# A change to a kernel

A Trainium2 kernel in raw Bass. Each change is traced through the code before it is run; then its result is given, and at the end why.

## The inputs

From the reference program:

~~~python
kernel_name = 'mk_gnn_resnorm_d2_gnn_r8_f70c3b'
~~~

The reference program's inputs, by name, type and shape:

~~~text
x: float32 [1250, 512]
src: int32 [21250]
dst: int32 [21250]
node_vec1: float32 [1250, 1]
L0_gnn_W1: float32 [512, 1024]
L0_gnn_b1: float32 [1024]
L0_gnn_W2: float32 [1024, 512]
L0_gnn_b2: float32 [512]
L0_gnn_eps: float32 [1]
L1_gnn_f_w1: float32 [64, 16]
L1_gnn_f_b1: float32 [16]
L1_gnn_f_w2: float32 [16, 16]
L1_gnn_f_b2: float32 [16]
L1_gnn_s1_w: float32 [4, 16, 512]
L1_gnn_s1_b: float32 [4, 512]
L1_gnn_b1_w: float32 [4, 16, 512]
L1_gnn_b1_b: float32 [4, 512]
L1_gnn_wq: float32 [4, 512, 512]
L1_gnn_bq: float32 [4, 512]
L1_gnn_wk: float32 [4, 512, 512]
L1_gnn_bk: float32 [4, 512]
L1_gnn_wv: float32 [4, 512, 512]
L1_gnn_bv: float32 [4, 512]
L1_gnn_wo: float32 [4, 512, 512]
L1_gnn_bo: float32 [4, 512]
L1_gnn_s2_w: float32 [4, 16, 512]
L1_gnn_s2_b: float32 [4, 512]
L1_gnn_b2_w: float32 [4, 16, 512]
L1_gnn_b2_b: float32 [4, 512]
L1_gnn_m_w1: float32 [4, 512, 512]
L1_gnn_m_b1: float32 [4, 512]
L1_gnn_m_w2: float32 [4, 512, 512]
L1_gnn_m_b2: float32 [4, 512]
~~~

## The kernel

This version passes the check below. Parts that the changes do not touch are left out, as marked.

~~~python
from contextlib import ExitStack
import numpy as np
import concourse.bass as bass
from concourse import mybir
ALU = mybir.AluOpType
ACT = mybir.ActivationFunctionType
AX = mybir.AxisListType
F32 = mybir.dt.float32
F32R = mybir.dt.float32r
BF16 = mybir.dt.bfloat16
F16 = mybir.dt.float16
I32 = mybir.dt.int32
P = 128
N = 1250
D = 512
E = 21250
H1 = 1024
L = 4
H = 4
KD = D // P
NT = -(-N // P)
NP = NT * P
ET = 125
NE = E // ET
BATCH = 2
NEP = 2 * NE + 4
NOTHING = -1e30
LOWEST = -1e29
EPS = 1e-5
BANK = 512
ROUND = 12582912.0
TWO_PI = (6.28125, 0.0019353071693331003, 1.0253131677018246e-11)
GROUPS = [(0, 512), (512, 512), (1024, N - 1024)]
TILES_OF = [range(0, 4), range(4, 8), range(8, NT)]
NG = NT // 2
UNITS = [(g, h, s) for g in range(NG) for h in range(H) for s in range(2)]
def rows(t):
    return min(P, N - t * P)
BOTH, DVE, SCALAR = ("act", "dve"), ("dve",), ("act",)
def l0_jobs():
    jobs = [("XT", t, 0, SCALAR) for t in range(NT)]
    jobs += [("NB", m, g, DVE) for g in range(3) for m in range(KD)]
    jobs += [("H", m, g, SCALAR) for g in range(3) for m in range(H1 // P)]
    jobs += [("Y", t, 0, DVE) for t in range(NT)]
    return jobs
def wo_m1_jobs():
    jobs = []
    for i in range(NT + 2):
        if i < NT:
            jobs += [("OS", i, 0, ()), ("WO", i, 0, DVE), ("FS", i, 0, DVE), ("FB", i, 0, DVE)]
        if i == 3:
            jobs.append(("W", "M1", 0, ()))
        if i >= 2:
            jobs.append(("T", i - 2, 0, BOTH))
            for g, tiles in enumerate(TILES_OF):
                if i - 2 == tiles[-1]:
                    jobs += [("M1", m, g, SCALAR) for m in range(KD)]
    at = max(n for n, job in enumerate(jobs) if job[:3] == ("M1", KD - 1, 1)) + 1
    return jobs[:at] + [("W", "M2", 0, ())] + jobs[at:]
def m2_qkv_jobs(m2=True, qkv=True):
    jobs = []
    for i in range(NT + 2):
        if m2 and i < NT:
            jobs.append(("M2", i, 0, DVE))
        if not qkv:
            continue
        if i < NT:
            jobs += [("FS", i, 0, DVE), ("FB", i, 0, DVE)]
        if i == 3:
            jobs.append(("W", "Q", 0, ()))
        if i >= 2:
            jobs.append(("T", i - 2, 0, BOTH))
            for g, tiles in enumerate(TILES_OF):
                if i - 2 == tiles[-1]:
                    jobs += [("Q", m, g, DVE) for m in range(KD)]
    if qkv:
        jobs.append(("W", "K", 0, ()))
        jobs += [("K", m, g, BOTH) for g in range(3) for m in range(KD)]
        at = max(n for n, job in enumerate(jobs) if job[:3] == ("K", KD - 1, 1)) + 1
        jobs = jobs[:at] + [("W", "V", 0, ())] + jobs[at:]
        jobs += [("V", t, 0, DVE) for t in range(NT)]
    return jobs
class Jobs:
    def __init__(self, jobs, before=None):
        n = dict(before.end) if before else {"made": 0, "act": 0, "dve": 0}
        self.jobs, self.products = jobs, []
        self.made, self.read, self.bank, self.last_reader = {}, {}, {}, {}
        for kind, a, b, readers in jobs:
# ... lines 89 to 101 left out
    def __init__(self, made, act, dve, block):
        self.made, self.act, self.dve, self.block = made, act, dve, block
def gnn_kernel(nc, x_in, src, dst, noise, W1, b1, W2, b2, eps0, f_w1, f_b1, f_w2, f_b2, s1_w, s1_b,
# ... lines 105 to 107 left out
    qkv0 = Jobs(m2_qkv_jobs(m2=False), l0)
    wo_m1 = Jobs(wo_m1_jobs())
    m2_qkv = Jobs(m2_qkv_jobs(), wo_m1)
    m2_last = Jobs(m2_qkv_jobs(qkv=False), wo_m1)
    start, per = qkv0.end, m2_qkv.end
    U = len(UNITS)
    GH = NG * H
    def now(i, eng=None):
        v = {k: i * per[k] + start[k] for k in ("made", "act", "dve")}
        if eng is not None:
            v = {k: eng.snap(x_) for k, x_ in v.items()}
        return Now(v["made"], v["act"], v["dve"], i)
    zero_now = Now(0, 0, 0, -1)
    last = now(L - 1)
    W_IN_BLOCK = {"WO": 3, "M1": 4, "M2": 5, "Q": 6, "K": 7, "V": 8}
    def w_index(kind, block):
        return 6 * block + W_IN_BLOCK[kind]
    def w_place(kind):
        return (W_IN_BLOCK[kind] + 1) % 2
    def w_loads(kind, block):
        c = W_IN_BLOCK[kind]
        return 3 * block + ((c + 1) // 2 if c % 2 else c // 2 + 1)
    x_first = nc.dram_tensor("x_first", (NT * P, D), F32, kind="Internal").ap()
    mask_dram = nc.dram_tensor("mask_dram", (NT, P, NP), F32, kind="Internal").ap()
    with ExitStack() as ctx:
        def sb(name, shape, dt=F32):
            return ctx.enter_context(nc.sbuf_tensor(name, shape, dt))
        def sem(name):
            return ctx.enter_context(nc.semaphore(name))
        ident = sb("ident", [P, P])
        ones = sb("ones", [P, P])
        rep = sb("rep", [P, P])
        stat6 = sb("stat6", [P, NT, 6])
        mv = sb("mv", [P, NT, 2])
        rstd = sb("rstd", [P, NT])
        ve = sb("ve", [P, NT])
        half = sb("half", [P, 1])
        small = sb("small", [P, 2, 4])
        edge = sb("edge", [ET, 2, NEP])
        eps1 = sb("eps1", [P, 1])
        table = sb("table", [1, 3, NT], I32)
        col_bias = sb("col_bias", [P, 3, KD])
        l0_bias = sb("l0_bias", [P, H1 // P])
        f_bias = sb("f_bias", [16, 2])
        SLAB = [("x", 20480), ("cond", 5120), ("q", 20480), ("kh", 40960), ("v", 20480), ("yp", 43008),
                ("w", 32768), ("y", 4096), ("film", 4096), ("film_raw", 4096), ("row_bias", 6144)]
        base = -(-nc.sbuf_base // 32) * 32
        sb("slab", [P, sum(n for _, n in SLAB) // 4 + 8])
        offset = {}
        for name, size in SLAB:
            offset[name] = base
            base += size
        def at(part, plus, name, shape, dt=F32):
            return nc.alloc_sbuf_tensor_at(name, shape, dt, offset=offset[part] + plus)
# ... lines 162 to 201 left out
        ps = ctx.enter_context(nc.psum_tensor("ps", [P, 8, BANK], F32))
        ps_flat = ps[:].rearrange("p b c -> p (b c)")
        idx_in, x_in_s, small_in, noise_in = sem("idx_in"), sem("x_loaded"), sem("small_in"), sem("noise_in")
        w1_in, w2_in, b2_in = sem("w1_in"), sem("w2_in"), sem("b2_in")
        consts = sem("consts")
        idx_t, tiles_s = sem("idx_transposed"), sem("edge_tables")
        dv = sem("dve_step")
        hot_ready, hot_used = sem("hot_ready"), sem("hot_used")
        block_counted, counts_out = sem("block_counted"), sem("counts_out")
        cond_mm, cond_dve, cond_act = sem("cond_mm"), sem("cond_dve"), sem("cond_act")
        made = sem("product_made")
        read = {"act": sem("act_read_product"), "dve": sem("dve_read_product")}
        stat_s, mv_ready, rstd_ready, ve_s = sem("stats_made"), sem("mean_var_ready"), sem("rstd_ready"), sem("ve")
        xn_done, biased = sem("normed"), sem("bias_added")
        l0_twice, l0_ready = sem("x_twice"), sem("l0_normed")
        mask_ln, mask_dve, mask_ready, mask_saved = sem("mask_ln"), sem("mask_dve"), sem("mask_ready"), [sem(f"mask_saved_{n}") for n in range(2)]
        mask_in = [sem(f"mask_in_{n}") for n in range(3)]
        padded, tails_clear = sem("padding_cleared"), sem("tails_clear")
        w_in = [sem("w_in_first"), sem("w_in_second")]
        w_high, w_ready = sem("w_high"), sem("w_ready")
        bqk_in, mb1_in, film_in = sem("bq_bk_in"), sem("m_b1_in"), sem("film_in")
        bv_in, bo_in, mb2_in = sem("bv_in"), sem("bo_in"), sem("m_b2_in")
        film_hi, film_ready = sem("film_high"), sem("film_ready")
        q_high, q_ready = sem("q_high"), sem("q_ready")
        o_high, o_ready = sem("o_high"), sem("o_ready")
        h_high, h_ready = sem("h_high"), sem("h_ready")
        scored, masked, negm_s, exp_done = sem("scored"), sem("masked"), sem("neg_max"), sem("exp_done")
        den_s, rep_ready = sem("denominator"), sem("reciprocal_spread")
        turned, pT_out, summed, head_out = sem("turned"), sem("weights_out"), sem("summed"), sem("head_out")
        x1_saved, x1_in, added, y_out, out_s = sem("x1_saved"), sem("x1_in"), sem("x1_added"), sem("y_out"), sem("out_written")
        passed = sem("passed_waits")
        block = ctx.enter_context(nc.Block())
        @block.sync
        def _(sp):
# ... lines 236 to 251 left out
            def load_col(n, b, i, s_):
                sp.dma_start(col_bias[:, n, :], b[i].rearrange("(m p) -> p m", p=P),
                             allow_slow_non_contiguous=True).then_inc(s_, 16)
            def load_row(n, b, i, s_):
                sp.dma_start(row_bias[:, n, :], b[bass.ds(i, 1)].broadcast_to([P, D])).then_inc(s_, 16)
            def load_film(i, sw, sb_, bw, bb):
                for c, (wt, bt) in enumerate(((sw, sb_), (bw, bb))):
                    for r in range(3):
                        sp.dma_start(film_raw[32 * r:32 * r + 16, c * D:(c + 1) * D], wt[i]).then_inc(film_in, 16)
                        sp.dma_start(film_raw[32 * r + 16:32 * r + 17, c * D:(c + 1) * D], bt[bass.ds(i, 1)]).then_inc(film_in, 16)
            def load_w(kind, wt, i):
                p = w_place(kind)
                sp.dma_start(w_raw[:, p, 1, :, :], wt[i].rearrange("(k p) n -> p k n", p=P)).then_inc(w_in[p], 16)
# ... lines 265 to 279 left out
            for t in range(NT):
                sp.wait_ge(l0_ready, t + 1)
                sp.dma_start(x_first[t * P:t * P + rows(t)], x[0:rows(t), t, :]).then_inc(x1_saved, 16)
            sp.wait_ge(made, qkv0.made["Q", KD - 1, 2])
            load_w("V", wv, 0)
            def block_loads(c, more):
# ... lines 286 to 299 left out
                if more:
# ... lines 301 to 306 left out
                    load_film(i + 1, s1_w, s1_b, b1_w, b1_b)
                sp.wait_ge(made, c.made + wo_m1.made["WO", NT - 1, 0])
                load_w("M2", m_w2, i)
                if more:
                    sp.wait_ge(made, c.made + wo_m1.made["M1", KD - 1, 2])
                    load_w("Q", wq, i + 1)
                    sp.wait_ge(biased, i * 2 * NT + 2 * NT)
                    sp.wait_ge(h_ready, (i + 1) * 3 * KD)
                    load_row(2, m_b2, i + 1, mb2_in)
                    load_col(2, m_b1, i + 1, mb1_in)
                    sp.wait_ge(made, c.made + m2_qkv.made["M2", NT - 1, 0])
                    load_w("K", wk, i + 1)
                    sp.wait_ge(made, c.made + m2_qkv.made["Q", KD - 1, 2])
                    load_w("V", wv, i + 1)
            with sp.Fori(0, L - 1) as i:
                block_loads(now(i, sp), True)
            block_loads(last, False)
            sp.wait_ge(made, last.made + m2_last.end["made"])
            sp.wait_ge(x1_saved, 16 * NT)
            sp.dma_start(x1[:, 0:NT - 1, :], x_first[0:(NT - 1) * P].rearrange("(t p) d -> p t d", p=P)).then_inc(x1_in, 16)
            sp.dma_start(x1[0:rows(NT - 1), NT - 1, :], x_first[(NT - 1) * P:N]).then_inc(x1_in, 16)
# ... lines 328 to 330 left out
            sp.wait_ge(out_s, 16 * NT)
        @block.gpsimd
        def _(pool):
            nc.gpsimd.memset(ident[:], 0.0).then_inc(consts, 1)
            nc.gpsimd.memset(ones[:], 1.0).then_inc(consts, 1)
            nc.gpsimd.memset(zero[:], 0.0).then_inc(consts, 1)
            nc.gpsimd.memset(half[:], -0.5).then_inc(consts, 1)
            nc.gpsimd.memset(edge[:], -1.0).then_inc(consts, 1)
            pool.wait_ge(consts, 5)
            nc.gpsimd.affine_select(out=ident[:], in_=ident[:], compare_op=ALU.not_equal, fill=1.0, base=0,
                                    pattern=[[-1, P]], channel_multiplier=1).then_inc(consts, 1)
            nc.gpsimd.iota(iota_n[:], [[1, NP]], base=0, channel_multiplier=0,
                           allow_small_or_imprecise_dtypes=True).then_inc(consts, 1)
            nc.gpsimd.iota(tl_i32[:], [[1, NE]], base=0, channel_multiplier=0).then_inc(consts, 1)
            nc.gpsimd.iota(rep[0:32, 0:1].bitcast(I32), [[0, 1]], base=1, channel_multiplier=1).then_inc(consts, 1)
            def rstd_of(t, n):
                R = rows(t)
                pool.wait_ge(mv_ready, n + 1)
                pool.sem_inc(passed)
                nc.gpsimd.tensor_scalar(ve[0:R, t:t + 1], mv[0:R, t, 1:2], EPS, None, ALU.add).then_inc(ve_s, 1)
                pool.wait_ge(ve_s, n + 1)
                nc.gpsimd.tensor_tensor(rstd[0:R, t:t + 1], ve[0:R, t:t + 1], half[0:R, :], ALU.pow).then_inc(rstd_ready, 1)
            pool.wait_ge(cond_mm, 6)
            nc.gpsimd.memset(film_raw[:], 0.0).then_inc(padded, 1)
            def split_film(n):
                pool.wait_ge(film_in, (n + 1) * 12 * 16)
                pool.sem_inc(passed)
                nc.gpsimd.tensor_copy(film[:], film_raw[:]).then_inc(film_hi, 1)
                pool.wait_ge(film_hi, n + 1)
                nc.gpsimd.tensor_tensor(film[64:96, :], film_raw[64:96, :], film[64:96, :].bitcast(F32),
                                        ALU.subtract).then_inc(film_ready, 1)
                pool.wait_ge(film_ready, n + 1)
            pool.wait_ge(made, l0.made["NB", KD - 1, 2])
            pool.wait_ge(x_in_s, 32)
            pool.wait_ge(b2_in, 16)
            for t in range(NT):
                xt = x[0:rows(t), t, :]
                nc.gpsimd.tensor_tensor(xt, xt, xt, ALU.add).then_inc(l0_twice, 1)
                pool.wait_ge(l0_twice, 2 * t + 1)
                nc.gpsimd.tensor_tensor(xt, xt, row_bias[0:rows(t), 2, :], ALU.add).then_inc(l0_twice, 1)
            split_film(0)
            for t in range(NT):
                rstd_of(t, t)
            def norm(n, bias_row, bias_in, value):
                for t in range(NT + 1):
                    if t < NT:
                        rstd_of(t, (n + 1) * NT + t)
                    if t >= 1:
                        R = rows(t - 1)
                        if t == 1:
                            pool.wait_ge(bias_in, value)
                        pool.wait_ge(xn_done, n * NT + t)
                        nc.gpsimd.tensor_tensor(x[0:R, t - 1, :], x[0:R, t - 1, :], row_bias[0:R, bias_row, :],
                                                ALU.add).then_inc(biased, 1)
            norm(0, 1, bo_in, 16)
            def pool_block(c, more):
                i = c.block
                pool.wait_ge(made, c.made)
                split_film(2 * i + 1)
                norm(2 * i + 1, 2, mb2_in, i * 16 + 16)
                if more:
                    pool.wait_ge(made, c.made + wo_m1.made["FB", NT - 1, 0])
                    split_film(2 * i + 2)
                    norm(2 * i + 2, 1, bo_in, i * 16 + 32)
            with pool.Fori(0, L - 1) as i:
                pool_block(now(i, pool), True)
            pool_block(last, False)
            for t in range(NT):
                rstd_of(t, (2 * L + 1) * NT + t)
        @block.scalar
        def _(act):
# ... lines 402 to 406 left out
            cps = ps_flat[:, 0:NP].rearrange("p (i d) -> p i d", d=P)
            act.sem_inc(counts_out)
            act.wait_ge(cond_mm, 3)
            with act.Fori(0, NT) as j:
                act.wait_ge(block_counted, j + 1)
                nc.scalar.copy(counts[:, :, bass.ds(j * P, P)], cps).then_inc(counts_out, 1)
            for t in range(NT):
                R = rows(t)
# ... lines 415 to 417 left out
            for t in range(NT):
                act.wait_ge(mask_dve, 2 * t + 1)
                nc.scalar.activation(mask_log[:, t % 2, :], mask_log[:, t % 2, :], ACT.Ln).then_inc(mask_ln, 1)
            for kind, a, b, readers in l0.jobs:
                if kind != "H":
                    continue
                if (a, b) == (0, 0):
                    act.wait_ge(mask_ready, NT)
                act.wait_ge(made, l0.made[kind, a, b])
                c0, cn = GROUPS[b]
                nc.scalar.activation(hidden[:, a, c0:c0 + cn], ps[:, l0.bank[kind, a, b], 0:cn], ACT.Relu,
                                     bias=l0_bias[:, a:a + 1]).then_inc(read["act"], 1)
            def products(jl, c):
                for kind, a, b, readers in jl.jobs:
                    if kind == "W":
                        p = w_place(a)
                        n = w_index(a, c.block)
                        act.wait_ge(w_in[p], w_loads(a, c.block) * 16)
                        nc.scalar.copy(w[:, p, 0, :, :], w_raw[:, p, 1, :, :]).then_inc(w_high, 1)
                    elif kind == "OS":
                        R = rows(a)
                        if a == 0:
                            act.wait_ge(head_out, c.block * GH + GH)
                        nc.scalar.copy(yT[:, 0, :, a * P:a * P + R], q[:, :, a * P:a * P + R]).then_inc(o_high, 1)
                    elif "act" in readers:
                        act.wait_ge(made, c.made + jl.made[kind, a, b])
                        bank = ps[:, jl.bank[kind, a, b], :]
                        if kind == "T":
                            R = rows(a)
                            nc.scalar.copy(yT[:, 0, :, a * P:a * P + R],
                                           bank.rearrange("p (k r) -> p k r", r=P)[:, :, 0:R]).then_inc(read["act"], 1)
                        elif kind == "K":
                            c0, cn = GROUPS[b]
                            if (a, b) == (0, 0):
                                act.wait_ge(bqk_in, c.block * 32 + 64)
                            nc.scalar.activation(kh[:, 0, a, c0:c0 + cn], bank[:, 0:cn], ACT.Identity,
                                                 bias=col_bias[:, 1, a:a + 1]).then_inc(read["act"], 1)
                        else:
                            c0, cn = GROUPS[b]
                            n = b * KD + a
                            if n == 0:
                                act.wait_ge(mb1_in, c.block * 16 + 16)
                            if n >= 2:
                                act.wait_ge(h_ready, c.block * 3 * KD + n - 1)
                            nc.scalar.activation(relu_out[:, n % 2, 0:cn], bank[:, 0:cn], ACT.Relu,
                                                 bias=col_bias[:, 2, a:a + 1]).then_inc(read["act"], 1)
                            act.wait_ge(read["act"], c.act + jl.read[(kind, a, b), "act"])
                            nc.scalar.copy(kh[:, 0, a, c0:c0 + cn], relu_out[:, n % 2, 0:cn]).then_inc(h_high, 1)
            def q_part(gh, i):
                g, h = gh // H, gh % H
                wd = rows(2 * g) + rows(2 * g + 1)
                if gh >= 2:
                    act.wait_ge(scored, i * U + 2 * gh - 2)
                nc.scalar.copy(q_parts[:, gh % 2, 0, 0:wd], q[:, h, g * 2 * P:g * 2 * P + wd]).then_inc(q_high, 1)
            def attention(c):
                i = c.block
                def exp(u):
                    g, h, k = UNITS[u]
                    R = rows(2 * g + k)
                    act.wait_ge(negm_s, i * U + u + 1)
                    nc.scalar.activation(s[0:R, u % 2, :], s[0:R, u % 2, :], ACT.Exp, bias=small[0:R, u % 2, 1:2],
                                         accum_out=small[0:R, u % 2, 2:3]).then_inc(exp_done, 1)
                act.wait_ge(made, c.made)
                act.wait_ge(read["dve"], c.dve)
                q_part(0, i)
                q_part(1, i)
                exp(0)
                for u, (g, h, k) in enumerate(UNITS):
                    gh = u // 2
                    if u + 1 < U:
                        exp(u + 1)
                    if k == 1 and gh + 2 < GH:
                        q_part(gh + 2, i)
                    R = rows(2 * g + k)
                    act.wait_ge(turned, i * U + u + 1)
                    if gh >= 2 and k == 0:
                        act.wait_ge(head_out, i * GH + gh - 1)
                    turn = ps_flat[:, 3 * BANK:3 * BANK + (NT + 1) * P].rearrange("p (t r) -> p t r", r=P)
                    nc.scalar.copy(pT[:, gh % 2, :, k * P:k * P + R], turn[:, :, 0:R]).then_inc(pT_out, 1)
                    if u == U // 2:
                        act.wait_ge(w_in[w_place("WO")], w_loads("WO", i) * 16)
                        nc.scalar.copy(w[:, w_place("WO"), 0, :, :], w_raw[:, w_place("WO"), 1, :, :]).then_inc(w_high, 1)
            products(qkv0, zero_now)
            with act.Fori(0, L - 1) as i:
                c = now(i, act)
                attention(c)
                products(wo_m1, c)
                products(m2_qkv, c)
            attention(last)
            products(wo_m1, last)
        @block.vector
        def _(dve):
            step = [0]
            def chain(ins):
                step[0] += 1
                ins.then_inc(dv, 1)
                dve.wait_ge(dv, step[0])
            dve.wait_ge(consts, 9)
            freq = rep[0:32, 1:2]
            chain(nc.vector.tensor_copy(freq, rep[0:32, 0:1].bitcast(I32)))
            chain(nc.vector.tensor_scalar(freq, freq, float(np.float32(2.0 * np.pi / 16)), None, ALU.mult))
            dve.wait_ge(noise_in, 16)
            ph, kk = phase[0:32, 0, :], phase[0:32, 1, :]
            chain(nc.vector.tensor_scalar(ph, ph, freq, None, ALU.mult))
            chain(nc.vector.tensor_scalar(kk, ph, float(1.0 / (2.0 * np.pi)), ROUND, ALU.mult, ALU.add))
            chain(nc.vector.tensor_scalar(kk, kk, ROUND, None, ALU.subtract))
            for part in TWO_PI:
                chain(nc.vector.scalar_tensor_tensor(ph, kk, -part, ph, ALU.mult, ALU.add))
            nc.vector.tensor_scalar(emb[0:32, 0, :], ph, 3.1415925, -3.1415925, ALU.min, ALU.max).then_inc(cond_dve, 1)
            dve.wait_ge(cond_dve, 1)
            chain(nc.vector.scalar_tensor_tensor(kk, emb[0:32, 0, :], -1.0, emb[0:32, 0, :], ALU.mult, ALU.max))
            nc.vector.tensor_scalar(emb[0:32, 1, :], kk, -1.0, float(np.pi / 2), ALU.mult, ALU.add).then_inc(cond_dve, 1)
            dve.wait_ge(idx_in, 64)
            for a in range(2):
# ... lines 532 to 571 left out
            chain(nc.vector.reciprocal(emb[0:16, 1, :], emb[0:16, 1, :]))
            nc.vector.tensor_tensor(emb[0:16, 2, :], emb[0:16, 0, :], emb[0:16, 1, :], ALU.mult).then_inc(cond_dve, 1)
            chain(nc.vector.memset(emb[0:32, 3, :], 1.0))
            dve.wait_ge(cond_mm, 6)
# ... lines 576 to 579 left out
            nc.vector.tensor_tensor(cond[32:64, :], emb[0:32, 3, :], cond[0:32, :].bitcast(F32),
                                    ALU.subtract).then_inc(cond_dve, 1)
            dve.wait_ge(cond_dve, 7)
            chain(nc.vector.tensor_scalar(eps1[:], eps1[:], 1.0, None, ALU.add))
# ... lines 584 to 602 left out
            def stats(t, n):
                R = rows(t)
                nc.vector.bn_stats(stat6[0:R, t, :], x[0:R, t, :]).then_inc(stat_s, 1)
                dve.wait_ge(stat_s, n + 1)
                dve.sem_inc(passed)
                nc.vector.bn_aggr(mv[0:R, t, :], stat6[0:R, t, :]).then_inc(mv_ready, 1)
            def mask_tile(t):
                if t == 0:
                    dve.wait_ge(counts_out, NT + 1)
                if t >= 2:
                    dve.wait_ge(mask_saved[t % 2], 16 * (t // 2))
                nc.vector.tensor_scalar(mask_log[:, t % 2, :], counts[:, t, :], 1.0, None, ALU.max).then_inc(mask_dve, 1)
                nc.vector.tensor_scalar(mask_out[:, t % 2, :], counts[:, t, :], 0.5, NOTHING, ALU.is_lt,
                                        ALU.mult).then_inc(mask_dve, 1)
                dve.wait_ge(mask_dve, 2 * t + 2)
                dve.wait_ge(mask_ln, t + 1)
                nc.vector.tensor_tensor(mask_out[:, t % 2, :], mask_out[:, t % 2, :], mask_log[:, t % 2, :],
                                        ALU.add).then_inc(mask_ready, 1)
            for kind, a, b, readers in l0.jobs:
                if "dve" not in readers:
                    continue
                if kind == "NB":
# ... lines 625 to 631 left out
                    nc.vector.scalar_tensor_tensor(q[:, a, c0:c0 + cn], xT[:, a, c0:c0 + cn], eps1[:, 0:1],
                                                   bank[:, 0:cn], ALU.mult, ALU.add).then_inc(read["dve"], 1)
                else:
                    R = rows(a)
# ... lines 636 to 639 left out
                    dve.wait_ge(read["dve"], l0.read[(kind, a, b), "dve"])
                    stats(a, a)
            for t in range(NT):
                R = rows(t)
                dve.wait_ge(rstd_ready, t + 1)
                nc.vector.tensor_scalar(x[0:R, t, :], x[0:R, t, :], mv[0:R, t, 0:1], rstd[0:R, t:t + 1],
                                        ALU.subtract, ALU.mult).then_inc(l0_ready, 1)
                dve.wait_ge(l0_ready, t + 1)
                stats(t, NT + t)
            nc.vector.memset(kh[:, :, :, N:NP].bitcast(F32), 0.0).then_inc(tails_clear, 1)
            nc.vector.memset(v[:, NT - 1, :], 0.0).then_inc(tails_clear, 1)
            dve.wait_ge(tails_clear, 2)
            dve.wait_ge(x1_saved, 16 * NT)
            def products(jl, c, norm):
                before = norm * NT
                for kind, a, b, readers in jl.jobs:
                    R = rows(a) if kind not in ("Q", "K", "M1", "W") else P
                    if kind == "W":
                        p = w_place(a)
                        n = w_index(a, c.block)
                        dve.wait_ge(w_high, n + 1)
                        nc.vector.tensor_tensor(w[:, p, 1, :, :], w_raw[:, p, 1, :, :], w[:, p, 0, :, :].bitcast(F32),
                                                ALU.subtract).then_inc(w_ready, 1)
                        continue
                    if kind == "OS":
                        dve.wait_ge(o_high, c.block * NT + a + 1)
                        tile = slice(a * P, a * P + R)
                        nc.vector.tensor_tensor(yT[:, 1, :, tile], q[:, :, tile], yT[:, 0, :, tile].bitcast(F32),
                                                ALU.subtract).then_inc(o_ready, 1)
                        continue
                    if kind == "M1":
# ... lines 671 to 673 left out
                        nc.vector.tensor_tensor(kh[:, 1, a, c0:c0 + cn], relu_out[:, n % 2, 0:cn],
                                                kh[:, 0, a, c0:c0 + cn].bitcast(F32), ALU.subtract).then_inc(h_ready, 1)
                        continue
                    if kind == "FS":
# ... lines 678 to 686 left out
                    if kind == "T":
                        turned_tile = bank.rearrange("p (k r) -> p k r", r=P)[:, :, 0:R]
                        high = yT[:, 0, :, a * P:a * P + R].bitcast(F32)
                        nc.vector.tensor_tensor(yT[:, 1, :, a * P:a * P + R], turned_tile, high,
                                                ALU.subtract).then_inc(read["dve"], 1)
                    elif kind == "Q":
                        c0, cn = GROUPS[b]
                        if (a, b) == (0, 0):
                            dve.wait_ge(bqk_in, c.block * 32 + 64)
                        nc.vector.tensor_scalar(q[:, a, c0:c0 + cn], bank[:, 0:cn], col_bias[:, 0, a:a + 1],
                                                float(P ** -0.5), ALU.add, ALU.mult).then_inc(read["dve"], 1)
                    elif kind == "K":
                        c0, cn = GROUPS[b]
                        nc.vector.scalar_tensor_tensor(kh[:, 1, a, c0:c0 + cn], bank[:, 0:cn], col_bias[:, 1, a:a + 1],
                                                       kh[:, 0, a, c0:c0 + cn].bitcast(F32), ALU.add,
                                                       ALU.subtract).then_inc(read["dve"], 1)
                    elif kind == "V":
                        if a == 0:
                            dve.wait_ge(bv_in, c.block * 16 + 32)
                        nc.vector.tensor_tensor(v[0:R, a, :], bank[0:R, :], row_bias[0:R, 0, :],
                                                ALU.add).then_inc(read["dve"], 1)
                    else:
                        done = before if kind == "WO" else norm_before_m2(jl, c)
                        dve.wait_ge(biased, done + a + 1 - (NT if kind == "WO" else 0))
                        nc.vector.tensor_tensor(x[0:R, a, :], bank[0:R, :], x[0:R, a, :], ALU.add).then_inc(read["dve"], 1)
                        dve.wait_ge(read["dve"], mine)
                        if kind == "WO" or jl is m2_qkv:
                            stats(a, before + NT + a)
            def norm_before_m2(jl, c):
                return (2 * c.block + 1) * NT
            def norm_tile(jl, c, before, a):
                R = rows(a)
                dve.wait_ge(rstd_ready, before + NT + a + 1)
                if a >= 2:
                    dve.wait_ge(made, c.made + jl.made["T", a - 2, 0])
                nc.vector.tensor_scalar(y[0:R, a % 2, :], x[0:R, a, :], mv[0:R, a, 0:1], rstd[0:R, a:a + 1],
                                        ALU.subtract, ALU.mult).then_inc(xn_done, 1)
                dve.wait_ge(xn_done, before + a + 1)
                dve.wait_ge(made, c.made + jl.made["FS", a, 0])
                nc.vector.scalar_tensor_tensor(y[0:R, a % 2, :], ps[0:R, jl.bank["FS", a, 0], :], 1.0, y[0:R, a % 2, :],
                                               ALU.add, ALU.mult).then_inc(read["dve"], 1)
                dve.wait_ge(read["dve"], c.dve + jl.read[("FS", a, 0), "dve"])
                dve.wait_ge(made, c.made + jl.made["FB", a, 0])
                nc.vector.tensor_tensor(y[0:R, a % 2, :], ps[0:R, jl.bank["FB", a, 0], :], y[0:R, a % 2, :],
                                        ALU.add).then_inc(read["dve"], 1)
            def attention(c):
                i = c.block
                def q_part(gh):
                    g, h = gh // H, gh % H
                    wd = rows(2 * g) + rows(2 * g + 1)
                    dve.wait_ge(q_high, i * GH + gh + 1)
                    nc.vector.tensor_tensor(q_parts[:, gh % 2, 1, 0:wd], q[:, h, g * 2 * P:g * 2 * P + wd],
                                            q_parts[:, gh % 2, 0, 0:wd].bitcast(F32), ALU.subtract).then_inc(q_ready, 1)
                def mask(u):
                    g, h, k = UNITS[u]
                    t = 2 * g + k
                    R = rows(t)
                    if h == 0:
                        loads = len(range(t % 3, NT, 3))
                        dve.wait_ge(mask_in[t % 3], i * 16 * loads + 16 * (t // 3 + 1))
                    dve.wait_ge(scored, i * U + u + 1)
                    if u >= 2:
                        dve.wait_ge(turned, i * U + u - 1)
                    dve.sem_inc(passed)
                    nc.vector.tensor_tensor_reduce(s[0:R, u % 2, :], ps_flat[0:R, 0:NP], masks[0:R, t % 3, :],
                                                   1.0, LOWEST, ALU.add, ALU.max, small[0:R, u % 2, 0:1]).then_inc(masked, 1)
                    dve.wait_ge(masked, i * U + u + 1)
                    nc.vector.tensor_scalar(small[0:R, u % 2, 1:2], small[0:R, u % 2, 0:1], -1.0, None,
                                            ALU.mult).then_inc(negm_s, 1)
                q_part(0)
                q_part(1)
                mask(0)
                for u, (g, h, k) in enumerate(UNITS):
                    if u + 1 < U:
                        mask(u + 1)
                    if k == 1 and u // 2 + 2 < GH:
                        q_part(u // 2 + 2)
                    R = rows(2 * g + k)
                    dve.wait_ge(exp_done, i * U + u + 1)
                    nc.vector.tensor_scalar(small[0:R, u % 2, 2:3], small[0:R, u % 2, 2:3], 0.5, None,
                                            ALU.max).then_inc(den_s, 1)
                    dve.wait_ge(den_s, (i * U + u) * 2 + 1)
                    nc.vector.reciprocal(small[0:R, u % 2, 3:4], small[0:R, u % 2, 2:3]).then_inc(den_s, 1)
                    dve.wait_ge(den_s, (i * U + u) * 2 + 2)
                    if u >= 1:
                        dve.wait_ge(turned, i * U + u)
                    nc.vector.tensor_scalar(rep[0:R, :], ones[0:R, :], small[0:R, u % 2, 3:4], None,
                                            ALU.mult).then_inc(rep_ready, 1)
                    for gh in [u // 2 - 1] * (k == 1 and u >= 2) + [u // 2] * (u == U - 1):
                        gg, hh = gh // H, gh % H
                        wd = rows(2 * gg) + rows(2 * gg + 1)
                        dve.wait_ge(summed, i * GH + gh + 1)
                        dve.wait_ge(pT_out, i * U + 2 * gh + 2)
                        nc.vector.tensor_tensor(q[:, hh, gg * 2 * P:gg * 2 * P + wd], ps[:, 6 + gh % 2, 0:wd],
                                                pT[:, gh % 2, NT, 0:wd], ALU.mult).then_inc(head_out, 1)
                    if u == U // 2:
                        p = w_place("WO")
                        dve.wait_ge(w_high, w_index("WO", i) + 1)
                        nc.vector.tensor_tensor(w[:, p, 1, :, :], w_raw[:, p, 1, :, :], w[:, p, 0, :, :].bitcast(F32),
                                                ALU.subtract).then_inc(w_ready, 1)
            products(qkv0, zero_now, 0)
            with dve.Fori(0, L - 1) as i:
                c = now(i, dve)
                attention(c)
                products(wo_m1, c, 2 * i + 1)
                products(m2_qkv, c, 2 * i + 2)
            attention(last)
            products(wo_m1, last, 2 * L - 1)
            products(m2_last, last, 2 * L)
            dve.wait_ge(x1_in, 32)
            for t in range(NT):
                R = rows(t)
# ... lines 799 to 801 left out
            for t in range(NT):
                R = rows(t)
                dve.wait_ge(rstd_ready, (2 * L + 1) * NT + t + 1)
                nc.vector.tensor_scalar(x[0:R, t, :], x[0:R, t, :], mv[0:R, t, 0:1], rstd[0:R, t:t + 1],
                                        ALU.subtract, ALU.mult).then_inc(y_out, 1)
        @block.tensor
        def _(pe):
# ... lines 809 to 847 left out
            def bank_of(jl, key, c):
                n = jl.products.index(key)
                if n >= 8:
                    old = jl.products[n - 8]
                    e = jl.last_reader[old]
                    pe.wait_ge(read[e], (c.act if e == "act" else c.dve) + jl.read[old, e])
                return ps[:, jl.bank[key], :]
            for kind, a, b, readers in l0.jobs:
                bank = bank_of(l0, (kind, a, b), zero_now)
                if kind == "XT":
                    R = rows(a)
                    for k in range(KD):
                        mine = nc.tensor.transpose(bank[:, k * P:k * P + R], x[0:R, a, k * P:(k + 1) * P], ident[0:R, 0:R])
                elif kind == "NB":
                    c0, cn = GROUPS[b]
                    for k in range(NT):
                        R = rows(k)
# ... lines 865 to 874 left out
                else:
                    R = rows(a)
# ... lines 877 to 883 left out
            PARTS = ((1, 0), (0, 1), (0, 0))
            def three_passes(to, left, right, first=True, final=True):
                for n, (a, b) in enumerate(PARTS):
                    mine = mm(to, left(a), right(b), start=first and n == 0, stop=final and n == 2)
                return mine
            def products(jl, c, norm):
                for kind, a, b, readers in jl.jobs:
                    if not readers:
                        continue
                    bank = bank_of(jl, (kind, a, b), c)
                    if kind in ("FS", "FB"):
                        R = rows(a)
                        if a == 0 and kind == "FS":
                            pe.wait_ge(film_ready, norm + 1)
                        c0 = 0 if kind == "FS" else D
                        mine = mm(bank[0:R, :], cond[:, a * P:a * P + R], film[:, c0:c0 + D], start=True, stop=True)
                    elif kind == "T":
                        R = rows(a)
                        pe.wait_ge(read["dve"], c.dve + jl.read[("FB", a, 0), "dve"])
                        for k in range(KD):
                            mine = nc.tensor.transpose(bank[:, k * P:k * P + R], y[0:R, a % 2, k * P:(k + 1) * P],
                                                       ident[0:R, 0:R])
                    elif kind in ("Q", "K", "M1"):
                        c0, cn = GROUPS[b]
                        p = w_place(kind)
                        if (a, b) == (0, 0):
                            pe.wait_ge(w_ready, w_index(kind, c.block) + 1)
                        if a == 0 and kind != "K":
                            pe.wait_ge(read["dve"], c.dve + jl.read[("T", TILES_OF[b][-1], 0), "dve"])
                        for k in range(KD):
                            mine = three_passes(bank[:, 0:cn], lambda n: w[:, p, n, k, a * P:(a + 1) * P],
                                                lambda n: yT[:, n, k, c0:c0 + cn], k == 0, k == KD - 1)
                    else:
                        R = rows(a)
                        p = w_place(kind)
                        left = kh if kind == "M2" else yT
                        if a == 0:
                            pe.wait_ge(w_ready, w_index(kind, c.block) + 1)
                        if kind == "WO":
                            pe.wait_ge(o_ready, c.block * NT + a + 1)
                        if kind == "M2":
                            pe.wait_ge(h_ready, c.block * 3 * KD + KD * (min(a // 4, 2) + 1))
                        for k in range(KD):
                            mine = three_passes(bank[0:R, :], lambda n: left[:, n, k, a * P:a * P + R],
                                                lambda n: w[:, p, n, k, :], k == 0, k == KD - 1)
                    mine.then_inc(made, 1)
            def attention(c):
                i = c.block
                def scores(u):
                    g, h, k = UNITS[u]
                    R = rows(2 * g + k)
                    gh = u // 2
                    if k == 0:
                        pe.wait_ge(q_ready, i * GH + gh + 1)
                    if u >= 1:
                        pe.wait_ge(masked, i * U + u)
                    for b, (c0, cn) in enumerate(((0, 512), (512, 512), (1024, 256))):
                        mine = three_passes(ps[0:R, b, 0:cn], lambda n: q_parts[:, gh % 2, n, k * P:k * P + R],
                                            lambda n: kh[:, n, h, c0:c0 + cn])
                    mine.then_inc(scored, 1)
                def weigh(gh, part):
                    g, h = gh // H, gh % H
                    wd = rows(2 * g) + rows(2 * g + 1)
                    if part == 0:
                        pe.wait_ge(pT_out, i * U + 2 * gh + 2)
                        if gh >= 2:
                            pe.wait_ge(head_out, i * GH + gh - 1)
                    for t in range(5 * part, 5 * part + 5):
                        mine = mm(ps[:, 6 + gh % 2, 0:wd], v[:, t, h * P:(h + 1) * P], pT[:, gh % 2, t, 0:wd],
                                  start=(t == 0), stop=(t == NT - 1))
                    if part == 1:
                        mine.then_inc(summed, 1)
                pe.wait_ge(read["act"], c.act)
                pe.wait_ge(read["dve"], c.dve)
                scores(0)
                for u, (g, h, k) in enumerate(UNITS):
                    R = rows(2 * g + k)
                    if u + 1 < U:
                        scores(u + 1)
                    if u >= 2:
                        weigh(u // 2 - 1, k)
                    pe.wait_ge(exp_done, i * U + u + 1)
                    pe.wait_ge(rep_ready, i * U + u + 1)
                    if u >= 1:
                        pe.wait_ge(pT_out, i * U + u)
                    turn = ps_flat[:, 3 * BANK:]
                    for t in range(NT):
                        nc.tensor.transpose(turn[:, t * P:t * P + R], s[0:R, u % 2, t * P:(t + 1) * P], ident[0:R, 0:R])
                    nc.tensor.transpose(turn[:, NT * P:NT * P + R], rep[0:R, :], ident[0:R, 0:R]).then_inc(turned, 1)
                for part in range(2):
                    weigh(GH - 1, part)
                pe.wait_ge(pT_out, i * U + U)
# ... lines 976 to 979 left out
            with pe.Fori(0, L - 1) as i:
                c = now(i, pe)
                attention(c)
                products(wo_m1, c, 2 * i + 1)
                pe.wait_ge(read["act"], c.act + wo_m1.end["act"])
                pe.wait_ge(read["dve"], c.dve + wo_m1.end["dve"])
                products(m2_qkv, c, 2 * i + 2)
            attention(last)
            products(wo_m1, last, 2 * L - 1)
            pe.wait_ge(read["act"], last.act + wo_m1.end["act"])
            pe.wait_ge(read["dve"], last.dve + wo_m1.end["dve"])
            products(m2_last, last, 2 * L)
_INS = ['x', 'src', 'dst', 'node_vec1', 'L0_gnn_W1', 'L0_gnn_b1', 'L0_gnn_W2', 'L0_gnn_b2', 'L0_gnn_eps',
# ... lines 993 to 996 left out
def kernel(**inputs):
# ... lines 998 to 1003 left out
    for name in _INS:
        a = _np.ascontiguousarray(inputs[name])
        arrays[f"in_{name}_dram"] = a
        args.append(nc.dram_tensor(f"in_{name}_dram", a.shape, _mybir.dt.from_np(a.dtype), kind="ExternalInput").ap())
    args.append(nc.dram_tensor("out_dram", (N, D), F32, kind="ExternalOutput").ap())
# ... lines 1009 to 1012 left out
~~~

## The check

Each version is built for the chip and then run in the instruction-level simulator with its race detector on. The run must end, and the outputs must be finite and agree with the reference within bounds. A version can fail by a data race, a semaphore race, a deadlock, NaN or inf, wrong values, a read of memory that it has not written, or a refusal by the build. The simulator fills memory that was never written with NaN and refuses most reads of bytes that still belong to an earlier tile.

## Change 1, to the kernel above

~~~diff
--- before.py
+++ after.py
@@ -46,8 +46,15 @@
 def wo_m1_jobs():
     jobs = []
     for i in range(NT + 2):
+        ahead = 2
+        if i == 0:
+            jobs += [("OS", t, 0, ()) for t in range(ahead)]
+        if i + ahead < NT:
+            jobs.append(("OS", i + ahead, 0, ()))
         if i < NT:
-            jobs += [("OS", i, 0, ()), ("WO", i, 0, DVE), ("FS", i, 0, DVE), ("FB", i, 0, DVE)]
+            jobs.append(("WO", i, 0, DVE))
+        if 1 <= i <= NT:
+            jobs += [("FS", i - 1, 0, DVE), ("FB", i - 1, 0, DVE)]
         if i == 3:
             jobs.append(("W", "M1", 0, ()))
         if i >= 2:
@@ -64,8 +71,8 @@
             jobs.append(("M2", i, 0, DVE))
         if not qkv:
             continue
-        if i < NT:
-            jobs += [("FS", i, 0, DVE), ("FB", i, 0, DVE)]
+        if 1 <= i <= NT:
+            jobs += [("FS", i - 1, 0, DVE), ("FB", i - 1, 0, DVE)]
         if i == 3:
             jobs.append(("W", "Q", 0, ()))
         if i >= 2:
@@ -141,6 +148,7 @@
         mv = sb("mv", [P, NT, 2])
         rstd = sb("rstd", [P, NT])
         ve = sb("ve", [P, NT])
+        shift = sb("shift", [P, NT])
         half = sb("half", [P, 1])
         small = sb("small", [P, 2, 4])
         edge = sb("edge", [ET, 2, NEP])
@@ -211,7 +219,8 @@
         cond_mm, cond_dve, cond_act = sem("cond_mm"), sem("cond_dve"), sem("cond_act")
         made = sem("product_made")
         read = {"act": sem("act_read_product"), "dve": sem("dve_read_product")}
-        stat_s, mv_ready, rstd_ready, ve_s = sem("stats_made"), sem("mean_var_ready"), sem("rstd_ready"), sem("ve")
+        stat_s, mv_ready, rstd_done, rstd_ready, ve_s = (
+            sem("stats_made"), sem("mean_var_ready"), sem("rstd_done"), sem("rstd_ready"), sem("ve"))
         xn_done, biased = sem("normed"), sem("bias_added")
         l0_twice, l0_ready = sem("x_twice"), sem("l0_normed")
         mask_ln, mask_dve, mask_ready, mask_saved = sem("mask_ln"), sem("mask_dve"), sem("mask_ready"), [sem(f"mask_saved_{n}") for n in range(2)]
@@ -349,7 +358,11 @@
                 pool.sem_inc(passed)
                 nc.gpsimd.tensor_scalar(ve[0:R, t:t + 1], mv[0:R, t, 1:2], EPS, None, ALU.add).then_inc(ve_s, 1)
                 pool.wait_ge(ve_s, n + 1)
-                nc.gpsimd.tensor_tensor(rstd[0:R, t:t + 1], ve[0:R, t:t + 1], half[0:R, :], ALU.pow).then_inc(rstd_ready, 1)
+                nc.gpsimd.tensor_tensor(rstd[0:R, t:t + 1], ve[0:R, t:t + 1], half[0:R, :], ALU.pow).then_inc(rstd_done, 1)
+                pool.wait_ge(rstd_done, n + 1)
+                pool.sem_inc(passed)
+                nc.gpsimd.tensor_scalar(shift[0:R, t:t + 1], mv[0:R, t, 0:1], -1.0, rstd[0:R, t:t + 1], ALU.mult,
+                                        ALU.mult).then_inc(rstd_ready, 1)
             pool.wait_ge(cond_mm, 6)
             nc.gpsimd.memset(film_raw[:], 0.0).then_inc(padded, 1)
             def split_film(n):
@@ -427,9 +440,16 @@
                 c0, cn = GROUPS[b]
                 nc.scalar.activation(hidden[:, a, c0:c0 + cn], ps[:, l0.bank[kind, a, b], 0:cn], ACT.Relu,
                                      bias=l0_bias[:, a:a + 1]).then_inc(read["act"], 1)
-            def products(jl, c):
+            def products(jl, c, norm):
                 for kind, a, b, readers in jl.jobs:
-                    if kind == "W":
+                    if kind == "FS":
+                        R = rows(a)
+                        act.wait_ge(rstd_ready, (norm + 1) * NT + a + 1)
+                        if a >= 2:
+                            act.wait_ge(made, c.made + jl.made["T", a - 2, 0])
+                        nc.scalar.activation(y[0:R, a % 2, :], x[0:R, a, :], ACT.Identity, bias=shift[0:R, a:a + 1],
+                                             scale=rstd[0:R, a:a + 1]).then_inc(xn_done, 1)
+                    elif kind == "W":
                         p = w_place(a)
                         n = w_index(a, c.block)
                         act.wait_ge(w_in[p], w_loads(a, c.block) * 16)
@@ -484,10 +504,10 @@
                 exp(0)
                 for u, (g, h, k) in enumerate(UNITS):
                     gh = u // 2
+                    if k == 1 and gh + 2 < GH:
+                        q_part(gh + 2, i)
                     if u + 1 < U:
                         exp(u + 1)
-                    if k == 1 and gh + 2 < GH:
-                        q_part(gh + 2, i)
                     R = rows(2 * g + k)
                     act.wait_ge(turned, i * U + u + 1)
                     if gh >= 2 and k == 0:
@@ -497,14 +517,14 @@
                     if u == U // 2:
                         act.wait_ge(w_in[w_place("WO")], w_loads("WO", i) * 16)
                         nc.scalar.copy(w[:, w_place("WO"), 0, :, :], w_raw[:, w_place("WO"), 1, :, :]).then_inc(w_high, 1)
-            products(qkv0, zero_now)
+            products(qkv0, zero_now, 0)
             with act.Fori(0, L - 1) as i:
                 c = now(i, act)
                 attention(c)
-                products(wo_m1, c)
-                products(m2_qkv, c)
+                products(wo_m1, c, 2 * i + 1)
+                products(m2_qkv, c, 2 * i + 2)
             attention(last)
-            products(wo_m1, last)
+            products(wo_m1, last, 2 * L - 1)
         @block.vector
         def _(dve):
             step = [0]
@@ -716,11 +736,6 @@
                 return (2 * c.block + 1) * NT
             def norm_tile(jl, c, before, a):
                 R = rows(a)
-                dve.wait_ge(rstd_ready, before + NT + a + 1)
-                if a >= 2:
-                    dve.wait_ge(made, c.made + jl.made["T", a - 2, 0])
-                nc.vector.tensor_scalar(y[0:R, a % 2, :], x[0:R, a, :], mv[0:R, a, 0:1], rstd[0:R, a:a + 1],
-                                        ALU.subtract, ALU.mult).then_inc(xn_done, 1)
                 dve.wait_ge(xn_done, before + a + 1)
                 dve.wait_ge(made, c.made + jl.made["FS", a, 0])
                 nc.vector.scalar_tensor_tensor(y[0:R, a % 2, :], ps[0:R, jl.bank["FS", a, 0], :], 1.0, y[0:R, a % 2, :],
@@ -757,10 +772,6 @@
                 q_part(1)
                 mask(0)
                 for u, (g, h, k) in enumerate(UNITS):
-                    if u + 1 < U:
-                        mask(u + 1)
-                    if k == 1 and u // 2 + 2 < GH:
-                        q_part(u // 2 + 2)
                     R = rows(2 * g + k)
                     dve.wait_ge(exp_done, i * U + u + 1)
                     nc.vector.tensor_scalar(small[0:R, u % 2, 2:3], small[0:R, u % 2, 2:3], 0.5, None,
@@ -772,6 +783,10 @@
                         dve.wait_ge(turned, i * U + u)
                     nc.vector.tensor_scalar(rep[0:R, :], ones[0:R, :], small[0:R, u % 2, 3:4], None,
                                             ALU.mult).then_inc(rep_ready, 1)
+                    if u + 1 < U:
+                        mask(u + 1)
+                    if k == 1 and u // 2 + 2 < GH:
+                        q_part(u // 2 + 2)
                     for gh in [u // 2 - 1] * (k == 1 and u >= 2) + [u // 2] * (u == U - 1):
                         gg, hh = gh // H, gh % H
                         wd = rows(2 * gg) + rows(2 * gg + 1)
~~~

### Trace

1. Hunks in order.
 - `wo_m1_jobs`: OS runs two tiles ahead; FS/FB of tile i-1 follow WO of tile i. Touches yT, PSUM banks, `made`/`read` counts.
 - `m2_qkv_jobs`: FS/FB also move one trip later.
 - New SBUF `shift` [P, NT], 40 bytes a partition; new semaphore `rstd_done`.
 - `rstd_of` (Pool): pow now raises `rstd_done`; a new op writes `shift` and raises `rstd_ready`.
 - Scalar `products`: takes `norm`; at FS it writes `y[0:R, a % 2, :]` from x, raises `xn_done`.
 - Scalar attention: `q_part` before `exp(u + 1)`. Call sites pass norm 0, 2i+1, 2i+2, 2L-1.
 - Vector `norm_tile`: loses two waits and the op that raised `xn_done`.
 - Vector attention: `mask(u + 1)` and `q_part` move behind the `rep` write.

2. Job order, wo_m1. Trip 0: OS0, OS1, OS2, WO0. Trip 1: OS3, WO1, FS0, FB0. Trip 2: OS4, WO2, FS1, FB1, T0. Trip 5: OS7, WO5, FS4, FB4, T3, then M1 of group 0. Trip 7: OS9, WO7, FS6, FB6, T5. Trip 10: FS9, FB9, T8. Trip 11: T9, then M1 of group 2. Every T(a) follows FB(a), and each OS(a) precedes WO(a). OS counts stay in order 0..9, so `o_high >= c.block * NT + a + 1` is met. Could T overwrite an unread yT tile? T0 is issued by PE after WO0 and writes tile 0 only; closed by TensorE completing matmuls in program order.

3. Does the chain Vector, Pool, Scalar cycle? Scalar at FS0 needs `rstd_ready`, hence Vector's stats of WO0, which Vector issues in trip 0. Pool at t=1 calls `rstd_of(1, ...)` first, needing WO1's stats; WO1 precedes FS0 on Vector. Scalar FS(a), a >= 2, waits for `made` of T(a-2), which lies in trip a while FS(a) lies in trip a+1. PE can reach it: T(a-2) needs FB(a-2) and older jobs, all ahead of FS(a). No cycle appears.

4. `rstd_of`: `pool.wait_ge(rstd_done, n + 1)` stands between pow and the pointer-scalar read, so the Q7 cores are ordered. `shift` is -mean*rstd, and Identity(scale*x+bias) equals (x-mean)*rstd. Both [R,1] operands of Scalar are behind `rstd_ready`. The operands are SBUF, fp32, same partitions; ScalarE takes scale and bias as [P,1] pointers. Values agree.

5. Reuse of rstd and shift: in later sections the next rewrite needs the next stats, which follow a WO or M2 result that waited on `biased`, which followed `xn_done`. That covers Scalar's reads. For the first overwrite, Vector's l0 use of rstd precedes `stats(t, NT + t)` through its `l0_ready` wait. mv is likewise read by Pool before `rstd_ready`.

6. y slots: FS0 and FS1 of a later section have no T wait of their own. T has readers BOTH, so Scalar itself waited for T8 and T9 of the section before. Vector's following use waits on `xn_done`. Closed for later sections.

7. Vector attention, u=0: exp_done 1, rep 0, then mask(1) waits scored 2, which PE issues at its trip 0 before needing `rep_ready`. Then Scalar's exp(1) waits negm 2. Middle u=5: mask(6) waits scored 7 and turned 5; PE's scores(6) needs masked 6 from mask(5), earlier, and q_ready for gh 3, made by Vector's q_part(3) at u=3. Last u=39: no mask; head_out for gh 18 and 19 as before. Overwriting s slot (u+1)%2 follows turned >= u, so transposes 0..u-1 are finished. No hang and no overlap.

8. Scalar attention: at u=2gh+1 the call is `q_part(gh + 2)`, waiting `scored >= i*U + 2gh + 2`, i.e. scores through u. PE issues scores(u) at its trip u-1; its trip u-1 asks nothing of exp(u+1). Closed.

9. Removed waits: which orders went with the Vector op that raised `xn_done`? In the initial phase Vector ran, before `products(qkv0, zero_now, 0)`, the lines `dve.wait_ge(tails_clear, 2)` and `dve.wait_ge(x1_saved, 16 * NT)`. Its first `xn_done` increment therefore came after every save of x to `x_first`. Scalar now raises `xn_done`; does it wait on `x1_saved` anywhere?

10. Scalar, qkv0: the first jobs are FS0, FB0 (trip 1, no M2 jobs). FS0 waits `rstd_ready >= (0 + 1) * 10 + 0 + 1 = 11`. That value comes from `rstd_of(0, 10)`, from mv of `stats(0, 10)`, issued right after `l0_ready` reaches 1. a=0 skips the T wait. Nothing in this path mentions `x1_saved`. FS1 waits for 12, also without T. FS2 waits for T0, which needs Vector's FB0 read, after the `x1_saved` wait; so tiles 2 to 9 remain ordered.

11. Consumer: Pool `norm(0, 1, bo_in, 16)`, t=1: `rstd_of(1, 11)`, `bo_in >= 16`, `xn_done >= 1`, then `x[0:R, 0, :] += row_bias`. t=2 does the same for tile 1 on `xn_done >= 2`. Meanwhile SP issues `sp.dma_start(x_first[...], x[0:rows(t), t, :]).then_inc(x1_saved, 16)` once `l0_ready >= t + 1`. The DMA reads x tile 0 while Pool may write it. The only completion signal is `x1_saved`, and in the printed lines only Vector and the final SP section wait for it.

12. Could `bo_in` close it? The loader of that row is among left-out SP lines. Row 1's first load serves norm 0, and `i * 16 + 32` for later norms shows one load before the loop and one per block. If the load precedes the saves, it orders nothing. After the saves such a load could stand only in the unseen part of `block_loads`, and the counts make that unlikely.

13. Can the race also corrupt values? If the DMA is late, `x_first` holds x plus bo for tile 0. On a usual schedule the DMA has microseconds while Pool does several small ops, so values may survive, but the accesses are unordered either way.

14. Remaining: the build. Forty bytes and one semaphore are small; the name `shift` is new. The final m2_last has no FS, and Scalar does not run it; final rstd comes from Pool as before.

15. Weighing: the reordering of jobs and of attention closes. The move of the normalisation to Scalar loses the order on `x1_saved` for tiles 0 and 1, and Pool's bias add then meets the save DMA's read of x with nothing between. The race detector should report it, unless an unseen line supplies the order. Forecast: a data race.

Verdict before the run: it fails with a data race (chance of passing: 12 in 100).

### Result

The version failed with a data race.

~~~text
RaceCondition: Single-core race (core 0)
WRITE(x_49) without proper synchronization with prior op READ(x_49) that updates x1_saved to 16, but this WRITE only waited on x1_saved >= 0. The prior op is SDMA packets on HWDGE queue of SP (qSPDynamicHW) engines 0,1,2,3,4,5,6,7,8,9,10,11,12,13,14,15 (#46 on engine 0).
Prior Instruction I-151 :  SP DMACopy wait:S[l0_normed]>=1 out=[dt.float32@x_first_set:[[512, 128], [1, 512]]] in=[dt.float32@x_49_set:[[5120, 128], [1, 512]]] queue=qSPDynamicHW mode=Copy oob_is_err=True cce_op=AluOpType.bypass single_packet=False ant_dge_precooked=True  update:S[x1_saved]+=16
Current Instruction I-533 :  PL TensorTensor wait:S[normed]>=1 out=[dt.float32@x_49_set:[[5120, 128], [1, 512]]] in=[dt.float32@x_49_set:[[5120, 128], [1, 512]], dt.float32@row_bias_t_64_set+512:[[1536, 128], [1, 512]]] op=AluOpType.add  update:S[bias_added]++1
~~~

## Trying a fix

Steps 9 to 11 found this fault: I-151 is the tile 0 save raising `x1_saved` to 16, I-533 Pool's add behind `normed` >= 1. Waiting for `x1_saved` on Scalar before its first `xn_done` increment restores the lost order for tiles 0 and 1.

~~~diff
--- before.py
+++ after.py
@@ -518,4 +518,5 @@
                         act.wait_ge(w_in[w_place("WO")], w_loads("WO", i) * 16)
                         nc.scalar.copy(w[:, w_place("WO"), 0, :, :], w_raw[:, w_place("WO"), 1, :, :]).then_inc(w_high, 1)
+            act.wait_ge(x1_saved, 16 * NT)
             products(qkv0, zero_now, 0)
             with act.Fori(0, L - 1) as i:
~~~

All ten saves must land before Scalar raises `xn_done`, so every Pool bias add follows them. The saves need only `l0_ready` 1 to 10, which Vector raises from Pool's first ten `rstd_of` calls, so the new wait closes no cycle. No count or allocation changes. The remaining risk is a second fault hidden by this early stop, such as an unprinted overlap with `y` or a left-out handler of FS; the printed orders all close, so a pass is likely. Chance of passing: 84 in 100.

The patched version passed the check.

The run confirms that Scalar's wait restores the lost order and that no second fault lay behind it in the simulator; the patched version was not run on a chip. The patch cures the fault. It gives up the overlap of Scalar's first normalisations with the saves: FS0 and FS1 only read x, so by the printed lines a wait on Pool inside `norm`, before its first bias add, would keep the order and leave that overlap. Placed before `norm(0, 1, bo_in, 16)` it would also hold back `rstd_of(0, 10)`, whose `rstd_ready` 11 FS0 waits for. The wait inside `norm` was not run.

## Why change 1 failed

The Trainium skill's DMA page gives the rule: only the full semaphore count shows that a transfer has landed, so a compute engine's write over its source has to be ordered after that count, unless something else proves the transfer complete. Before the change Vector raised `xn_done` behind `dve.wait_ge(x1_saved, 16 * NT)`, and Pool inherited the wait.

A chip is exposed too: nothing orders the DMA's read before the add, so a late save would put x plus bias into `x_first`, reloaded at the end as `x1`. How often that happens was not run.

The trace in hindsight. Steps 9 to 11 decided it, and they hold. Recounted: 40 units, 20 pairs, `rstd_ready` 11 at FS0, and tiles 2 to 9 ordered through T0 and Vector's FB0 read.

Step 12 rested on left-out loader lines; the message settles that `bo_in` supplied no order. Step 13's view of usual timing was a guess and stays not run. Tile 1 is likely exposed alike, though the message names only the first pair. The patched version keeps the reordered jobs and attention, and its pass supports their closings in the simulator only.

To carry over. When an operation that raises a semaphore moves to another engine, list the waits that stood earlier on the old engine and check that each consumer of the semaphore still gets those it relies on, above all a wait for a DMA still reading the buffer that the consumer overwrites.
